# A change to a kernel

A Trainium2 kernel in raw Bass. Each change is traced through the code before it is run; then its result is given, and at the end why.

## The inputs

From the reference program:

~~~python
kernel_name = 'mk_adaln_ffn_d2_seqx_r8_e472f6'
~~~

The reference program's inputs, by name, type and shape:

~~~text
x: float32 [32, 128, 128]
cond_1024: float32 [32, 128]
L0_cond_gate_w: float32 [384, 4]
L0_cond_gate_b: float32 [4]
L0_cond_time_w: float32 [128, 8]
L0_cond_time_b: float32 [8]
L0_cond_ew1: float32 [4, 128, 512]
L0_cond_eb1: float32 [4, 512]
L0_cond_ew2: float32 [4, 512, 128]
L0_cond_eb2: float32 [4, 128]
L0_cond_sw1: float32 [128, 512]
L0_cond_sb1: float32 [512]
L0_cond_sw2: float32 [512, 128]
L0_cond_sb2: float32 [128]
L0_ffn_w_router: float32 [128, 8]
L0_ffn_w_gating: float32 [128, 8]
L0_ffn_w_gate: float32 [8, 128, 512]
L0_ffn_w_up: float32 [8, 128, 512]
L0_ffn_w_down: float32 [8, 512, 128]
L1_cond_W_router: float32 [8, 256]
L1_cond_router_bias: float32 [8]
L1_cond_s_w1: float32 [2, 256, 128]
L1_cond_s_w3: float32 [2, 256, 128]
L1_cond_s_w2: float32 [2, 128, 256]
L1_cond_r_w1: float32 [8, 128, 128]
L1_cond_r_w2: float32 [8, 128, 128]
L1_ffn_U1: float32 [128, 32]
L1_ffn_V1: float32 [32, 512]
L1_ffn_b1: float32 [512]
L1_ffn_U2: float32 [512, 32]
L1_ffn_V2: float32 [32, 128]
L1_ffn_b2: float32 [128]
~~~

## The kernel

This version passes the check below. Parts that the changes do not touch are left out, as marked.

~~~python
from contextlib import ExitStack
import concourse.bass as bass
from concourse import mybir
ALU = mybir.AluOpType
ACT = mybir.ActivationFunctionType
F32 = mybir.dt.float32
F32R = mybir.dt.float32r
AX = mybir.AxisListType.X
P = 128
NB = 32
NT = NB * P
BLK = 512
NBLK = NT // BLK
SEG = (0, 42, 86, 128)
LATE = NBLK - 3
LAG = 5
NH = LAG + 1
NS = 4
NG = 3
NZ = 4
NO = 2
WARM = 2
# ... lines 23 to 30 stand in the diff
SMALL = _at
SOON = SM["m2"][1]
AW = 1024
BW = 1536
UP = 2048
# ... lines 36 to 43 stand in the diff
NR = 3
LOW = slice(64, 96)
# ... lines 46 to 52 stand in the diff
        self.sem, self.at = sem, {}
    def add(self, key):
        self.at[key] = len(self.at) + 1
    def of(self, key):
        return self.sem, self.at[key]
def plan():
    items = []
    for blk in range(FRONT):
# ... lines 61 to 63 left out
    for blk in range(FRONT, NBLK):
        items += [Item("A", blk, 0, f, f == 3) for f in range(4)]
    for ex in range(8):
        for blk in range(NBLK):
# ... lines 68 to 83 left out
def bc(ap, axis, shape):
    return ap.unsqueeze(axis).to_broadcast(shape)
def build(nc, x_d, small_d, pack_d, wa_d, wb_d, wc_d, wf_d, scr_d, wup_d, wdown_d, out_d):
    with ExitStack() as ctx:
        def sb(name, shape, dt=F32, c=None):
            return (c or ctx).enter_context(nc.sbuf_tensor(name, shape, dt))
        def sem(name):
            return ctx.enter_context(nc.semaphore(name))
# ... lines 92 to 98 stand in the diff
        ST = sb("ST", [P, 2, BW])
        CWB = sb("CWB", [P, 2, 4 * BLK])
        HH = sb("HH", [P, NH, BLK], F32R)
        HL = sb("HL", [P, NH, BLK], F32R)
        TMP = sb("TMP", [P, 2, BLK])
# ... lines 104 to 109 left out
        small4 = sb("small4", [P, 16, 4])
        pairs = sb("pairs", [P, 2, 4, NPAIR])
        WP = sb("WP", [P, NPAIR])
        index = sb("index", [P, NGRP, 9], mybir.dt.int32)
        sc = sb("sc", [P, NB])
        q0 = sb("q0", [P, 256])
        q1 = sb("q1", [P, 128])
        q2 = sb("q2", [P, 256])
        q3 = sb("q3", [P, 256])
        q4 = sb("q4", [P, 128])
        r0 = sb("r0", [P, 32])
# ... lines 121 to 127 stand in the diff
        GWD = sb("GWD", [P, NR, DROW], F32R, actx)
        WM = sb("WM", [P, 2, BLK], F32, actx)
        actx.close()
        Hf = sb("Hf", [P, NS, BLK])
        FOLD = sb("FOLD", [P, 12, 32])
        WBH1 = sb("WBH1", [P, BW], F32R)
        WBL1 = sb("WBL1", [P, BW], F32R)
        WCH = sb("WCH", [P, UP], F32R)
        WCL = sb("WCL", [P, UP], F32R)
        V2S = sb("V2S", [P, P], F32R)
        Sg = sb("Sg", [P, NG, BLK])
        WD = sb("WD", [P, 12, 4, 32], F32R)
        V1S = sb("V1S", [P, BLK], F32R)
        U2S = sb("U2S", [P, 4, 4, 32], F32R)
        PH = sb("PH", [P, BLK], F32R)
        PS = sb("PS", [P, 2, BLK], F32R)
        QS = sb("QS", [P, BLK], F32R)
        ps = [ctx.enter_context(nc.psum_tensor(f"ps{i}", [P, BLK], F32)) for i in range(8)]
        WBH, WBL = [WBH0, WBH1], [WBL0, WBL1]
        zb, ob, ab = ps[0:NZ], ps[NZ:NZ + NO], ps[NZ + NO:8]
        def S(name):
            return sm[:, SM[name][0]:SM[name][1]]
# ... lines 150 to 152 left out
        f_x = [sem(f"f_x{i}") for i in range(NBLK)]
        f_sm, f_sm2, f_pack = sem("f_sm"), sem("f_sm2"), sem("f_pack")
# ... lines 155 to 160 left out
        f_gx, f_gu, f_gd = [[sem(f"{n}{i}") for i in range(NR)] for n in ("f_gx", "f_gu", "f_gd")]
# ... lines 162 to 165 left out
        s_z = sem("s_z")
        s_down = sem("s_down")
        s_small = sem("s_small")
        s_act = sem("s_act")
        s_prod = sem("s_prod")
        s_gated = sem("s_gated")
        s_hi_act, s_hi_dve = sem("s_hi_act"), sem("s_hi_dve")
        s_lo_dve, s_lo_pool = sem("s_lo_dve"), sem("s_lo_pool")
        s_wa_hi, s_wa_lo, s_wa0_lo = sem("s_wa_hi"), sem("s_wa_lo"), sem("s_wa0_lo")
        s_w_hi, s_w_lo, s_u2 = sem("s_w_hi"), sem("s_w_lo"), sem("s_u2")
# ... lines 176 to 181 stand in the diff
        s_chain, s_gp, s_ein, s_exp, s_q4, s_tanh = [sem(n) for n in ("s_chain", "s_gp", "s_ein", "s_exp", "s_q4",
                                                                      "s_tanh")]
        s_gw, s_wr = sem("s_gw"), sem("s_wr")
        s_seg, s_sel, s_pairs, s_index, s_wm = [sem(n) for n in ("s_seg", "s_sel", "s_pairs", "s_index", "s_wm")]
        items = plan()
        slots = len(items) + LAG + 20
        for k, it in enumerate(items):
# ... lines 189 to 191 left out
        for n, it in enumerate(real):
            it.n = n
        pos = {(it.kind, it.blk, it.ex, it.f): it for it in real}
        downs = {}
        for it in real:
# ... lines 197 to 206 left out
        def when(times, after=0):
# ... lines 208 to 237 left out
        first_load = 19
# ... lines 239 to 245 stand in the diff
        fill_b |= {first_b[ex - 1] + 2: ex for ex in range(2, 8)}
# ... lines 247 to 253 left out
        for it in real:
# ... lines 255 to 268 left out
        for it in real:
# ... lines 270 to 290 left out
        def hidden(it):
            if it.kind in "AGF":
# ... lines 293 to 299 stand in the diff
                return s_gated, n_gated[it.n]
            if it.inplace:
# ... lines 302 to 311 left out
        for it in real:
            if it.kind != "F":
                key = (it.kind, it.blk, it.ex) if it.kind in "AGB" else ("C", it.blk)
# ... lines 315 to 319 left out
        def o_free(u):
            return (s_fin, u + 1) if u < n_units_ab else (s_ps, u - n_units_ab + 1)
        t_of = {}
        for it in real:
# ... lines 324 to 330 stand in the diff
        small = Order(s_small)
# ... lines 332 to 421 left out
        def ph_free(key):
            before = [k for k, v in ph.at.items() if v == ph.at[key] - 1]
# ... lines 424 to 433 left out
        for key in st_fills[1]:
            st_count[key] += 1
        def st_split(key):
            if key[0] == "B":
# ... lines 438 to 444 stand in the diff
            for ex in range(8):
                free = pos["R", b - 1, ex, 0].k if b else done("B", 4 * (ex // 4) + 3, 7, 3)
                gate_slots.setdefault(max(scr_slots["B", b // 4], free) + 1, []).append((b, ex))
        def gate_place(ex):
# ... lines 449 to 457 stand in the diff
                wh, wl = expert_weights(0 if it.kind == "A" else it.blk % NR + 1, 0)
# ... lines 459 to 478 left out
        def result_bias(g):
            return GWD[:, g % NR, 1024:1025].bitcast(F32)
        def result_mask(g):
            return GWD[:, g % NR, 1025:DROW].bitcast(F32)
# ... lines 483 to 487 left out
        def sync_program(e):
# ... lines 489 to 501 left out
            for k in range(slots):
# ... lines 503 to 524 left out
                for i, h in spilled.get(k, []):
                    d = wdown_d if h else wup_d
                    w = (GWD if h else GWU)[:, (i - 1) % NR, 0:1024]
# ... lines 528 to 536 stand in the diff
                    e.wait_ge(s_index, 1)
                    found = []
                    for g in range(NR):
                        found.append(sources(g))
# ... lines 541 to 551 stand in the diff
                if k in load_d:
                    g = load_d[k]
                    e.wait_ge(s_fin, pos["G", g - NR, 0, 3].u + 1)
                    load_down(e, g, found[g])
                if k in fill_b:
                    ex = fill_b[k]
                    slot = ex % 2
# ... lines 559 to 574 left out
                if k in fill_c:
                    i = fill_c[k]
                    slot = i % 2
# ... lines 578 to 589 left out
                if LAG <= k < len(items) + LAG and items[k - LAG]:
                    it = items[k - LAG]
                    if it.kind == "B" and it.last and it.blk % 4 == 3 and it.ex < 7:
                        g = it.blk // 4
                        e.wait_ge(s_fin, it.u + 1)
                        src = scr_d[0, g].rearrange("(e t) k -> e (t k)", e=8)[it.ex + 1].partition_broadcast(P)
                        e.dma_start(CWB[:, g, :], src).then_inc(f_cw[g], 16)
            for b in range(NBLK):
# ... lines 598 to 619 stand in the diff
                mm = e.matmul(ps[NZ - 1][:, :], AC[:, 4 * FRONT, :], block_sums(FRONT), start=i == 0, stop=i == WARM - 1)
            mm.then_inc(s_warm, 1)
            for k in range(slots):
                if k == g_in:
                    bk = ab_bank("gl")
# ... lines 625 to 632 left out
                if k == g_sort:
                    bk = ab_bank("t")
# ... lines 635 to 639 left out
                if k == g_table:
                    bk = ab_bank("t")
                    e.wait_ge(s_pairs, 1)
                    for x in range(4):
                        mm = e.matmul(bk[:, 264:264 + NPAIR], S("sample")[0:NB, :], pairs[0:NB, 0, x, :], start=x == 0,
                                      stop=x == 3)
                    mm.then_inc(s_small, 1)
# ... lines 647 to 653 stand in the diff
                                      start=x == 0, stop=x == 3)
                    mm.then_inc(s_small, 1)
                if k == text + 2:
                    e.wait_ge(*ab_free("text"))
                    e.wait_ge(s_gp, 2)
                    e.matmul(ab_bank("text")[:, 0:256], S("ones"), q0[:, 0:256], start=True, stop=True).then_inc(
                        s_small, 1)
                if k in route_a:
                    for b in route_a[k]:
                        bk = ab_bank(("A", "half", b // 4))
# ... lines 664 to 675 left out
                if k in route_b:
                    b = route_b[k]
                    bk = ab_bank(("B", b))
# ... lines 679 to 692 left out
                if k == fold:
                    bk = ab_bank("fold")
# ... lines 695 to 701 left out
                if k in last_mm:
                    b = last_mm[k]
                    bk = ab_bank(("y", b))
# ... lines 705 to 711 left out
        def up(e, it):
            for j, z in enumerate(it.z):
                if z >= NZ:
                    e.wait_ge(*z_free(z - NZ))
                elif z == NZ - 1:
                    e.wait_ge(s_warm, 1)
                if it.kind == "F":
                    if it.f == 0:
                        e.wait_ge(s_ps, it.blk + 1)
# ... lines 721 to 735 stand in the diff
                if it.kind == "S" and it.blk == 0 and fresh:
                    e.wait_ge(*w_hi.of("v2"))
                    e.wait_ge(s_u2, 4)
                if fresh and it.kind == "A":
                    if it.blk < NBLK - 2:
                        e.wait_ge(s_x_hi, it.blk + 1)
# ... lines 742 to 753 left out
                if fresh and it.kind == "A":
                    if it.blk == 0:
                        e.wait_ge(s_x_lo0, 1)
                    elif it.blk < NBLK - 2:
# ... lines 758 to 763 stand in the diff
                    e.wait_ge(s_b_lo, it.blk + 1)
                e.matmul(o, wh, tokens(it, 1), start=False, stop=True).then_inc(s_z, 1)
        def down(e, it):
            hs, n = it.n % NH, it.cols
            if it.kind in "SRF":
                bk = q_bank(it.blk) if it.kind == "F" else ob[it.u % NO]
# ... lines 770 to 782 left out
            bk = ob[it.u % NO]
# ... lines 784 to 801 left out
        def scalar_program(e):
# ... lines 803 to 813 left out
            for k in range(slots):
                if k == g_exp:
                    e.wait_ge(s_ein, 1)
                    e.activation(small4[0:NB, 5, :], small4[0:NB, 4, :], ACT.Exp).then_inc(s_exp, 1)
# ... lines 818 to 824 stand in the diff
                    u = q2[:, 0:256].rearrange("p (t c e) -> p t c e", c=2, e=8)
# ... lines 826 to 840 left out
                if k in low_rank:
                    b = low_rank[k]
                    e.wait_ge(s_down, pos["R", b, 7, 0].n + 1)
                    if ph_free(("P", b)):
                        e.wait_ge(*ph_free(("P", b)))
                    e.activation(PH[:, :], ob[pos["R", b, 7, 0].u % NO][:, :], ACT.Copy).then_inc(s_ph, 1)
                if k in read_q:
                    b = read_q[k]
# ... lines 849 to 854 stand in the diff
                    e.wait_ge(s_z, z + 1)
                    if it.kind in "AGF":
                        if not it.inplace:
                            e.wait_ge(*lo[it.n - NS])
                        if it.kind == "F":
                            bias = col("b1", it.f)
                        elif it.kind == "A":
                            bias = col("sb1", it.f)
# ... lines 863 to 869 stand in the diff
                    else:
                        if sg_free(it):
                            e.wait_ge(*sg_free(it))
                        e.activation(Sg[:, it.n % NG, :], zb[z % NZ][:, :], ACT.Silu).then_inc(s_act, 1)
                if 1 <= k <= len(items) and items[k - 1] and items[k - 1].hi_act:
                    it = items[k - 1]
                    e.wait_ge(*hidden(it))
                    if it.n >= NH:
                        e.wait_ge(s_down, it.n - NH + 1)
                    e.activation(HH[:, it.n % NH, 0:it.cols], hidden_place(it), ACT.Copy).then_inc(s_hi_act, 1)
                for it in read.get(k, ()):
                    if it.kind == "A" and it.blk < FRONT:
# ... lines 882 to 889 stand in the diff
                n_chain[0] += 1
                i.then_inc(s_chain, 1)
            def after():
                e.wait_ge(s_chain, n_chain[0])
            def gates(k):
                bk, bj = ab_bank("gl"), ab_bank("t")
# ... lines 896 to 904 stand in the diff
                    xv = XT[:, :, :].rearrange("p k n -> p (k n)").rearrange("p (b t) -> p b t", t=P)
                    if i == 0:
                        for b in range(4 * h, 4 * h + 4):
                            e.wait_ge(f_x[b], 16)
# ... lines 909 to 918 left out
                    e.scalar_tensor_tensor(out=sc[:, :], in0=sc[:, :], scalar=1.0, in1=S("cond"), op0=ALU.add,
                                           op1=ALU.mult).then_inc(s_gp, 1)
                if k == text:
                    e.tensor_tensor(q0[:, 0:256].rearrange("p (b e) -> p b e", e=8), bc(S("cond"), 2, [P, NB, 8]),
                                    bc(S("wrt"), 1, [P, NB, 8]), ALU.mult).then_inc(s_gp, 1)
# ... lines 924 to 949 left out
                if k == g_top:
# ... lines 951 to 960 left out
                    link(e.tensor_reduce(one(6), rank2, AX, ALU.max))
                    after()
# ... lines 963 to 987 stand in the diff
                    after()
                    e.tensor_tensor(pairs[0:NB, 0, :, :], bc(S("slot")[0:NB, :], 1, shape), bc(key, 2, shape),
                                    ALU.is_equal).then_inc(s_pairs, 1)
# ... lines 991 to 1007 left out
                if k == g_gate + 1:
                    shape = [NB, 4, NPAIR]
                    after()
                    e.wait_ge(s_pairs, 1)
# ... lines 1012 to 1047 stand in the diff
                u = q2[:, 0:256].rearrange("p (t c e) -> p t c e", c=2, e=8)
                w = q3[:, 0:256].rearrange("p (t c e) -> p t c e", c=2, e=8)
# ... lines 1050 to 1083 left out
                    e.tensor_copy(q3[:, 0:P], ab_bank(("A", "turn", g))[:, 0:P]).then_inc(s_ab, 1)
            def choose(g, k):
                s3 = [P, 16, 8]
                s, sel, rk = pick_place(g)
                hot = q1[:, 0:128].rearrange("p (t e) -> p t e", e=8)
# ... lines 1089 to 1147 left out
            def finish(it):
                bk = ob[it.u % NO]
                e.wait_ge(s_down, it.n + 1)
                if it.kind == "A":
                    e.wait_ge(*acc_done(NGRP - 1))
                    e.scalar_tensor_tensor(out=block_sums(it.blk), in0=bk[:, :], scalar=col("sb2"),
                                           in1=block_sums(it.blk), op0=ALU.add, op1=ALU.add).then_inc(s_fin, 1)
                    return
                t = t_of[it.kind, it.blk, it.ex]
# ... lines 1157 to 1168 stand in the diff
                    if g == 0 and it.ex == 0:
                        e.wait_ge(f_first[it.blk], 16)
                    elif it.blk % 4 == 0:
# ... lines 1172 to 1185 stand in the diff
                    b = split_a[k]
                    e.wait_ge(s_a_hi, b + 1)
                    e.tensor_tensor(XL[:, b, :], block_sums(b), XH[:, b, :].bitcast(F32), ALU.subtract).then_inc(
# ... lines 1189 to 1192 left out
                    e.tensor_copy(LR[:, 16 * g:16 * g + 16, :], ab_bank(("A", "half", g))[:, 0:256].rearrange(
                        "p (t e) -> p t e", e=16)).then_inc(s_ab, 1)
# ... lines 1195 to 1252 left out
                    e.scalar_tensor_tensor(out=PS[:, b % 2, :], in0=PH[:, :].bitcast(F32), scalar=col("m2"),
                                           in1=ob[pos["R", b, 7, 0].u % NO][:, :], op0=ALU.mult,
                                           op1=ALU.add).then_inc(s_ps, 1)
# ... lines 1256 to 1260 left out
                    e.scalar_tensor_tensor(out=QS[:, :], in0=PH[:, :].bitcast(F32), scalar=col("m2"),
                                           in1=q_bank(b)[:, :], op0=ALU.mult, op1=ALU.add).then_inc(s_ab, 1)
# ... lines 1263 to 1277 left out
                if k < len(items) and items[k] and items[k].kind == "R":
# ... lines 1279 to 1281 left out
                    e.wait_ge(*lo[it.n - NS])
                    e.tensor_tensor(Hf[:, it.n % NS, :], zb[it.z[0] % NZ][:, :], gate_place(it.ex),
# ... lines 1284 to 1290 stand in the diff
                            e.wait_ge(s_down, it.n - NH + 1)
                        e.tensor_copy(h, f).then_inc(s_hi_dve, 1)
                    if not it.lo_pool:
                        e.wait_ge(*hi[it.n])
                        e.tensor_tensor(l, f, h.bitcast(F32), ALU.subtract).then_inc(s_lo_dve, 1)
# ... lines 1296 to 1298 left out
        def gpsimd_program(e):
            e.memset(AC[:, 4 * FRONT:4 * FRONT + 4, :], 0.0).then_inc(s_zero, 1)
            e.memset(AC[:, 4 * FRONT + 4:NB + 4, :], 0.0).then_inc(s_zero, 1)
            e.wait_ge(s_wa_hi, 2)
# ... lines 1303 to 1309 stand in the diff
                    c = slice(h * 512, h * 512 + 512)
                    wh, wl = expert_weights(i, h)
                    e.wait_ge(f_st[1] if i == 1 else f_wa[i], 16)
                    if i > NR:
                        e.wait_ge(f_wex[i - NR - 1], 32)
                    e.tensor_copy(wh, stage_a[i][:, c]).then_inc(s_wa_hi, 1)
                    e.wait_ge(s_wa_hi, 2 * i + h + 1)
# ... lines 1317 to 1326 stand in the diff
                    e.wait_ge(*w_hi.of(("B", ex, j)))
                    e.tensor_tensor(WBL[ex % 2][:, c], ST[:, ex % 2, c], WBH[ex % 2][:, c].bitcast(F32),
                                    ALU.subtract).then_inc(s_w_lo, 1)
# ... lines 1330 to 1343 left out
                if k == folded + 1:
# ... lines 1345 to 1349 left out
                    e.tensor_tensor(WD[:, :, 3, :], FOLD[:, :, :], WD[:, :, 0, :].bitcast(F32),
# ... lines 1351 to 1365 stand in the diff
                    e.tensor_tensor(HL[:, it.n % NH, :], Hf[:, it.n % NS, :], HH[:, it.n % NH, :].bitcast(F32),
                                    ALU.subtract).then_inc(s_lo_pool, 1)
                for it in read.get(k, ()):
                    if it.kind == "G":
                        t = t_of["G", it.blk, 0]
# ... lines 1371 to 1377 stand in the diff
                        t = t_of["B", it.blk, it.ex]
                        e.wait_ge(s_fin, it.u + 1)
                        e.wait_ge(*acc_done(t - 1))
                        e.tensor_tensor(XT[:, it.blk, :], XT[:, it.blk, :], TMP[:, t % 2, :], ALU.add).then_inc(
# ... lines 1382 to 1384 left out
        def _(e):
            sync_program(e)
        @block.tensor
        def _(e):
            tensor_program(e)
        @block.scalar
        def _(e):
            scalar_program(e)
        @block.vector
        def _(e):
            vector_program(e)
        @block.gpsimd
        def _(e):
            gpsimd_program(e)
def kernel(**inputs):
# ... lines 1400 to 1407 left out
    def cols(v):
        return v.reshape(-1, P).T
    def every(v):
        return np.broadcast_to(v.reshape(1, -1), (P, v.size))
    x = a["x"][:, perm, :].reshape(NT, P).T
    part = np.arange(P)[:, None] // 32
    wr = a["L1_cond_W_router"]
    small = {
        "gw": rows(a["L0_cond_gate_w"]), "tw": a["L0_cond_time_w"], "wrx": wr[:, :P].T, "wrt": wr[:, P:].T,
        "rw": np.concatenate([a["L0_ffn_w_router"], a["L0_ffn_w_gating"]], 1),
        "gb": every(a["L0_cond_gate_b"]), "tb": every(a["L0_cond_time_b"]), "rb": every(a["L1_cond_router_bias"]),
# ... lines 1419 to 1426 stand in the diff
        "ident": np.eye(P, dtype=f32), "ones": np.ones((P, P), f32),
    }
    small = np.concatenate([small[n] for n in SM], 1)
# ... lines 1430 to 1462 left out
~~~

## The check

Each version is built for the chip and then run in the instruction-level simulator with its race detector on. The run must end, and the outputs must be finite and agree with the reference within bounds. A version can fail by a data race, a semaphore race, a deadlock, NaN or inf, wrong values, a read of memory that it has not written, or a refusal by the build. The simulator fills memory that was never written with NaN and refuses most reads of bytes that still belong to an earlier tile. The race detector takes semaphore waits and drains, with what follows from them, as order. Queue order serves between TensorE's matmuls and transposes, except in the row-tile case below; on another engine it does not order a compute instruction's write after an earlier compute instruction's read, whatever the distance. It also counts as data races, when nothing orders them, two engines on one PSUM bank and 32-partition quadrant, reads included; two matmuls from different row tiles of one tiling mode into one bank and quadrant; and two Pool instructions in which different Q7 cores both read or both write the same 16 partitions, the cores being counted from each operand's start partition. A wait on an engine's compute instruction covers its earlier compute instructions. Most reads of SBUF or PSUM bytes last written under another tensor's name are refused, padding included.

## Change 1, to the kernel above

~~~diff
--- before.py
+++ after.py
@@ -23,8 +23,8 @@
 SM = {}
 _at = 0
 for _name, _n in [("gw", 12), ("tw", 8), ("wrx", 8), ("wrt", 8), ("rw", 16), ("gb", 4), ("tb", 8), ("rb", 8),
-                  ("sb1", 4), ("sb2", 1), ("b1", 4), ("b2", 1), ("cond", 32), ("desc8", 8), ("four", 32),
-                  ("tri4", 16), ("group", 19), ("m2", 1), ("slot", 76), ("tri32", 32), ("sample", 128),
+                  ("sb1", 4), ("sb2", 1), ("b1", 4), ("b2", 1), ("cond", 32), ("desc8", 8),
+                  ("group", 13), ("m2", 1), ("slot", 68), ("upto", 160), ("tri32", 32), ("sample", 128),
                   ("ident", 128), ("ones", 128)]:
     SM[_name] = (_at, _at + _n)
     _at += _n
@@ -36,8 +36,14 @@
 DN = 1536
 FW = 1184
 BIG = 3e38
-NGRP = 19
-NPAIR = 4 * NGRP
+FULL, HALVES = 13, 8
+NGRP = FULL + HALVES
+NPAIR = 4 * FULL + 2 * HALVES
+def group_order():
+    full = [(4 * i, 4, i) for i in range(FULL)]
+    half = [(4 * FULL + 2 * i, 2, FULL + i) for i in range(HALVES)]
+    return [(full if c == "F" else half).pop(0) for c in "FFFHFHFFHFHFFHFHFHFFH"]
+GROUPS = group_order()
 FRONT = 6
 UROW = 1024 + 4
 DROW = 1024 + 1 + P
@@ -46,7 +52,7 @@
 class Item:
     def __init__(self, kind, blk, ex, f, last):
         self.kind, self.blk, self.ex, self.f, self.last = kind, blk, ex, f, last
-        self.cols = BLK
+        self.cols = GROUPS[blk][1] * P if kind == "G" else BLK
         self.inplace = kind in "AG" or (kind == "F" and blk >= LATE and f % 2 == 1)
 class Order:
     def __init__(self, sem):
@@ -92,7 +98,7 @@
         XT = sb("XT", [P, NBLK, BLK])
         XHL = sb("XHL", [P, NBLK, 2, BLK], F32R)
         XH, XL = XHL[:, :, 0, :], XHL[:, :, 1, :]
-        XS = XHL[:, :, :, :].rearrange("p b a (s t) -> p (b a s t)", t=P).rearrange("p (s a t) -> p s a t", a=2, t=P)
+        XSAMPLE = XT[:, :, :].rearrange("p b n -> p (b n)").rearrange("p (s t) -> p s t", t=P)
         sm = sb("sm", [P, SMALL])
         WBH0 = sb("WBH0", [P, BW], F32R)
         WBL0 = sb("WBL0", [P, BW], F32R)
@@ -121,7 +127,8 @@
         r1 = sb("r1", [P, 32])
         r2 = sb("r2", [P, 32])
         actx = ctx.enter_context(ExitStack())
-        GX = sb("GX", [P, NR, 4, 2, P], F32R, actx)
+        GX = sb("GX", [P, NR, BLK], F32, actx)
+        GHL = sb("GHL", [P, 2, 2, BLK], F32R, actx)
         AC = sb("AC", [P, NB + 4, P], F32, actx)
         WAS = sb("WAS", [P, 2, 2, 512], F32R, actx)
         GWU = sb("GWU", [P, NR, UROW], F32R, actx)
@@ -176,6 +183,7 @@
         s_fold, s_wd = sem("s_fold"), sem("s_wd")
         s_x_hi, s_x_lo0, s_x_lo, s_x_end = sem("s_x_hi"), sem("s_x_lo0"), sem("s_x_lo"), sem("s_x_end")
         s_a_hi, s_a_lo = sem("s_a_hi"), sem("s_a_lo")
+        s_g_hi, s_g_lo = sem("s_g_hi"), sem("s_g_lo")
         s_b_hi, s_b_lo = sem("s_b_hi"), sem("s_b_lo")
         s_fin, s_acc = sem("s_fin"), sem("s_acc")
         s_ab, s_ph, s_ps = sem("s_ab"), sem("s_ph"), sem("s_ps")
@@ -239,7 +247,9 @@
         split_x = {0: (2, 3), 7: (4,), 15: (5,)}
         g_in, g_best, g_top, g_exp, g_sort, g_key, g_pairs = 9, 10, 11, 12, 13, 14, 15
         g_table, g_gate, g_index, g_gates, g_weight = 17, 16, 18, 20, 21
-        split_end = {8: 6, 12: 7}
+        split_end = {pos["G", 2, 0, 0].k: (6, 0), pos["G", 2, 0, 2].k: (6, 1), pos["G", 6, 0, 0].k: (7, 0),
+                     pos["G", 6, 0, 2].k: (7, 1)}
+        split_g = {pos["G", g - 1, 0, 1].k if g else pos["G", 0, 0, 0].k - 1: g for g in range(NGRP)}
         first_b = [pos["B", 0, ex, 0].k for ex in range(8)]
         text = first_b[2]
         fill_b = {pos["G", 8, 0, 0].k: 0, first_b[0] + LAG + 10: 1}
@@ -293,7 +303,7 @@
                 return s_act, it.n + 1
             return (s_gated, n_gated[it.n]) if it.kind == "R" else (s_prod, n_prod[it.n])
         def hidden_place(it):
-            return zb[it.z[0] % NZ][:, :] if it.inplace else Hf[:, it.n % NS, :]
+            return zb[it.z[0] % NZ][:, 0:it.cols] if it.inplace else Hf[:, it.n % NS, :]
         def z_free(z):
             it, j = z_users[z]
             if it.kind == "R":
@@ -324,7 +334,7 @@
             if it.kind in "GB" and it.last:
                 t_of[it.kind, it.blk, it.ex] = len(t_of)
         def acc_done(t):
-            return s_acc, 4 * (t + 1) if t < NGRP else 3 * NGRP + t + 1
+            return s_acc, sum(GROUPS[g][1] for g in range(min(t + 1, NGRP))) + max(0, t + 1 - NGRP)
         def acc_a(b):
             return acc_done(NGRP - 1) if b < FRONT else (s_fin, pos["A", b, 0, 3].u + 1)
         ab_of, ab_done = {}, Order(s_ab)
@@ -438,7 +448,8 @@
                 return w_lo.of(("B", key[1], 2))
             return [w_lo.of(("C", 0, 512)), w_lo.of(("C", 1, 512)), small.of("fold"), w_hi.of("v2")][key[1]]
         last_a = pos["A", NBLK - 1, 0, 3].n + 1
-        load_x = {pos["G", g - NR, 0, 3].k + 1: g for g in range(NR, NGRP)}
+        load_x = {pos["G", g - NR, 0, 1].k: g for g in range(NR, NGRP)}
+        load_u = {pos["G", g - NR, 0, 3].k + 1: g for g in range(NR, NGRP)}
         load_d = {pos["G", g - NR, 0, 3].k + LAG + 1: g for g in range(NR, NGRP)}
         gate_slots = {}
         for b in range(NBLK):
@@ -449,9 +460,9 @@
             return CWB[:, ex // 4, (ex % 4) * BLK:(ex % 4) * BLK + BLK]
         stage_a = [ST[:, 0, 0:AW], ST[:, 1, 0:AW], CWB[:, 0, 0:AW], CWB[:, 0, AW:2 * AW], CWB[:, 1, 0:AW]]
         def tokens(it, part):
-            if it.kind == "G":
-                return GX[:, it.blk % NR, :, part, :]
-            return XS[:, 4 * it.blk:4 * it.blk + 4, part, :] if it.kind == "A" else XHL[:, it.blk, part, :]
+            return GHL[:, it.blk % 2, part, 0:it.cols] if it.kind == "G" else XHL[:, it.blk, part, :]
+        def tokens_loaded(g):
+            return f_gx[g % NR], 16 * sum(GROUPS[i][1] for i in range(g % NR, g + 1, NR))
         def up_weights(it, j):
             if it.kind in "AG":
                 a = it.f * P
@@ -528,9 +539,8 @@
                     e.wait_ge(s_wa_lo, 2 * i + h)
                     e.dma_start(d[i - 1, :, 0:1024], w.bitcast(F32)).then_inc(f_wex[i - 1], 16)
                 if k == first_load:
-                    e.wait_ge(s_x_hi, NBLK - 2)
-                    e.wait_ge(s_x_lo, NBLK - 3)
-                    e.wait_ge(s_x_end, 4)
+                    for b in range(NBLK):
+                        e.wait_ge(f_x[b], 16)
                     for i in range(4):
                         e.wait_ge(f_wex[i], 32)
                     e.wait_ge(f_pack, 32)
@@ -541,11 +551,15 @@
                         load_up(e, g, found[g])
                         load_tokens(e, g, found[g])
                         load_down(e, g, found[g])
+                    e.wait_ge(s_index, 2)
                     found.append(sources(NR))
                 if k in load_x:
                     g = load_x[k]
+                    e.wait_ge(s_g_lo, g - NR + 1)
+                    load_tokens(e, g, found[g])
+                if k in load_u:
+                    g = load_u[k]
                     e.wait_ge(s_act, pos["G", g - NR, 0, 3].n + 1)
-                    load_tokens(e, g, found[g])
                     load_up(e, g, found[g])
                     if g + 1 < NGRP:
                         found.append(sources(g + 1))
@@ -598,22 +612,21 @@
                 e.wait_ge(f_out[b], 16)
         def indices(engine, g, a, b, most):
             _, v = nc.values_load_multi_w_load_instructions(
-                index[0:1, g, a:b], engines=(engine,), min_val=0, max_val=most,
+                index[0:1, GROUPS[g][2], a:b], engines=(engine,), min_val=0, max_val=most,
                 skip_runtime_bounds_check_because="the table counts 32 samples and 4 experts and is clamped")
             return v
         def sources(g):
-            return indices(mybir.EngineType.SP, g, 0, 4, NB - 1) + indices(mybir.EngineType.SP, g, 4, 5, 3)
+            return indices(mybir.EngineType.SP, g, 0, GROUPS[g][1], NB - 1) + indices(mybir.EngineType.SP, g, 4, 5, 3)
         def load_tokens(e, g, v):
-            for j in range(4):
-                e.dma_start(GX[:, g % NR, j, :, :].bitcast(F32).rearrange("p a t -> p (a t)"),
-                            XS[:, bass.ds(v[j], 1), :, :].bitcast(F32).rearrange("p s a t -> p (s a t)")).then_inc(
-                                f_gx[g % NR], 16)
+            for j in range(GROUPS[g][1]):
+                e.dma_start(GX[:, g % NR, j * P:j * P + P],
+                            XSAMPLE[:, bass.ds(v[j], 1), :].rearrange("p s t -> p (s t)")).then_inc(f_gx[g % NR], 16)
         def load_up(e, g, v):
             e.dma_start(GWU[:, g % NR, :].bitcast(F32),
-                        wup_d[bass.ds(v[4], 1)].rearrange("x p n -> (x p) n")).then_inc(f_gu[g % NR], 16)
+                        wup_d[bass.ds(v[-1], 1)].rearrange("x p n -> (x p) n")).then_inc(f_gu[g % NR], 16)
         def load_down(e, g, v):
             e.dma_start(GWD[:, g % NR, :].bitcast(F32),
-                        wdown_d[bass.ds(v[4], 1)].rearrange("x p n -> (x p) n")).then_inc(f_gd[g % NR], 16)
+                        wdown_d[bass.ds(v[-1], 1)].rearrange("x p n -> (x p) n")).then_inc(f_gd[g % NR], 16)
         def tensor_program(e):
             e.wait_ge(s_zero, 1)
             for i in range(WARM):
@@ -647,7 +660,7 @@
                 if k == g_gates:
                     bk = ab_bank("t")
                     e.wait_ge(*small.of("table"))
-                    e.wait_ge(s_index, 1)
+                    e.wait_ge(s_index, 2)
                     e.wait_ge(s_pairs, 2)
                     for x in range(4):
                         mm = e.matmul(bk[:, 264 + NPAIR:264 + 2 * NPAIR], S("ones")[0:NB, :], pairs[0:NB, 1, x, :],
@@ -721,15 +734,13 @@
                     e.matmul(zb[z % NZ][:, :], V1S[:, it.f * P:it.f * P + P], PS[:, it.blk % 2, :], start=True,
                              stop=True).then_inc(s_z, 1)
                     continue
-                o = zb[z % NZ][:, :]
-                if it.kind in "AG":
-                    o = o.rearrange("p (s t) -> p s t", t=P)
+                o = zb[z % NZ][:, 0:it.cols]
                 wh, wl = up_weights(it, j)
                 fresh = it.f == 0 and j == 0 and it.ex == 0
                 if it.kind == "A" and it.blk == 0 and it.f == 0:
                     e.wait_ge(s_wa_hi, 1)
                 if it.kind == "G" and it.f == 0:
-                    e.wait_ge(f_gx[it.blk % NR], 64 * (it.blk // NR + 1))
+                    e.wait_ge(s_g_hi, it.blk + 1)
                     e.wait_ge(f_gu[it.blk % NR], 16 * (it.blk // NR + 1))
                 if it.kind == "B" and it.blk == 0 and it.f == 0:
                     e.wait_ge(*w_hi.of(("B", it.ex, j)))
@@ -758,6 +769,8 @@
                         e.wait_ge(s_x_lo, it.blk)
                     else:
                         e.wait_ge(s_x_end, 2 * it.blk - 10)
+                if fresh and it.kind == "G":
+                    e.wait_ge(s_g_lo, it.blk + 1)
                 if fresh and it.kind == "B":
                     e.wait_ge(s_a_lo, it.blk + 1)
                 if fresh and it.kind == "S":
@@ -818,7 +831,7 @@
                 if k in split_a:
                     b = split_a[k]
                     e.wait_ge(*acc_a(b))
-                    e.wait_ge(s_z, pos["G", NGRP - 1, 0, 3].z[0] + 1 if b < FRONT else pos["A", b, 0, 3].z[0] + 1)
+                    e.wait_ge(s_z, pos["A", b, 0, 3].z[0] + 1)
                     e.activation(XH[:, b, :], block_sums(b), ACT.Copy).then_inc(s_a_hi, 1)
                 if k in exp_a:
                     g = exp_a[k]
@@ -849,6 +862,13 @@
                     e.wait_ge(s_down, pos["F", b, 0, 3].n + 1)
                     e.wait_ge(*ph_free(("Q", b)))
                     e.activation(PH[:, :], q_bank(b)[:, :], ACT.Copy).then_inc(s_ph, 1)
+                if k in split_g:
+                    g = split_g[k]
+                    c = slice(0, GROUPS[g][1] * P)
+                    e.wait_ge(*tokens_loaded(g))
+                    if g >= 2:
+                        e.wait_ge(s_z, pos["G", g - 2, 0, 3].z[0] + 1)
+                    e.activation(GHL[:, g % 2, 0, c], GX[:, g % NR, c], ACT.Copy).then_inc(s_g_hi, 1)
                 if k < len(items) and items[k]:
                     it = items[k]
                     z = it.z[0]
@@ -863,7 +883,7 @@
                         else:
                             bias = biases(it.blk)[:, it.f:it.f + 1]
                             e.wait_ge(f_gu[it.blk % NR], 16 * (it.blk // NR + 1))
-                        e.activation(hidden_place(it), zb[z % NZ][:, :], ACT.Gelu_apprx_tanh,
+                        e.activation(hidden_place(it), zb[z % NZ][:, 0:it.cols], ACT.Gelu_apprx_tanh,
                                      bias=bias).then_inc(s_act, 1)
                     elif it.kind == "R":
                         e.activation(zb[z % NZ][:, :], zb[z % NZ][:, :], ACT.Gelu).then_inc(s_act, 1)
@@ -882,8 +902,6 @@
                         e.wait_ge(s_down, it.n + 1)
                         e.activation(block_sums(it.blk), ob[it.u % NO][:, :], ACT.Identity,
                                      bias=col("sb2")).then_inc(s_fin, 1)
-        def xs(b):
-            return XT[:, b, :].rearrange("p (s t) -> p s t", t=P)
         def vector_program(e):
             n_chain = [0]
             def link(i):
@@ -896,9 +914,12 @@
                 v = lambda i: bk[0:NB, 4 * i:4 * i + 4]
                 u = lambda i: small4[0:NB, i, :]
                 one = lambda i: small4[0:NB, 8 + i // 4, i % 4:i % 4 + 1]
-                mod, hot, sel, nq, first, wgt, key = small4[0:NB, 0:2, :], u(2), u(3), u(6), u(7), v(22), v(23)
+                mod, hot, sel, wgt, key = small4[0:NB, 0:2, :], u(2), u(3), v(22), v(23)
                 logit, scaled, shifted, prob, rank1, rest, rank2, both = [v(i) for i in (4, 5, 6, 10, 11, 12, 13, 14)]
                 diff, ex = u(4), u(5)
+                spare4 = small4[0:NB, 11:16, :].rearrange("p a b -> p (a b)")
+                fours, twos, full, most, room, at4 = [spare4[:, a:b] for a, b in ((0, 5), (5, 10), (10, 14), (14, 18))] + [
+                    u(6), u(7)]
                 desc = S("desc8")[0:NB, 4:8]
                 if 2 <= k <= 7:
                     h, i = (k - 2) // 3, (k - 2) % 3
@@ -963,25 +984,45 @@
                     e.scalar_tensor_tensor(out=sel, in0=rank2, scalar=one(6), in1=hot, op0=ALU.is_equal,
                                            op1=ALU.add).then_inc(s_sel, 1)
                 if k == g_key:
-                    more = pairs[0:NB, 0, 0, 0:32].rearrange("p (e j) -> p e j", j=8)
-                    upto = bk[0:NB, 64:80].rearrange("p (e j) -> p e j", j=4)
+                    shape = [NB, 5, 4, 8]
+                    more = pairs[0:NB, 0, :, :].rearrange("p x s -> p (x s)")[:, 0:160].rearrange(
+                        "p (a e j) -> p a e j", a=5, e=4)
+                    upto = S("upto")[0:NB, :].rearrange("p (a e j) -> p a e j", a=5, e=4)
+                    count, rank = bj[0:NB, 260:264], bj[0:NB, 256:260]
+                    odd, left, low, at2, end = [v(i) for i in (24, 25, 26, 27, 28)]
+                    def before(out, number):
+                        wide = bc(bc(number, 1, [NB, 5, 4]), 3, shape)
+                        link(e.tensor_tensor(more, wide, upto, ALU.is_gt))
+                        after()
+                        link(e.tensor_reduce(out, more.rearrange("p a e j -> p a (e j)"), AX, ALU.add))
+                        after()
+                    e.wait_ge(f_sm2, 16)
                     e.wait_ge(*small.of("sort"))
-                    link(e.tensor_tensor(more, bc(bj[0:NB, 260:264], 2, [NB, 4, 8]),
-                                         S("four")[0:NB, :].rearrange("p (e j) -> p e j", j=8), ALU.is_gt))
-                    after()
-                    link(e.tensor_reduce(nq, more, AX, ALU.add))
-                    after()
-                    link(e.tensor_tensor(upto, S("tri4")[0:NB, :].rearrange("p (e j) -> p e j", j=4),
-                                         bc(nq, 1, [NB, 4, 4]), ALU.mult))
-                    after()
-                    link(e.tensor_reduce(v(20), upto, AX, ALU.add))
-                    after()
-                    link(e.tensor_tensor(first, v(20), nq, ALU.subtract))
-                    after()
-                    link(e.scalar_tensor_tensor(out=v(21), in0=first, scalar=4.0, in1=bj[0:NB, 256:260], op0=ALU.mult,
+                    before(fours, count)
+                    link(e.tensor_tensor(full, fours[:, 1:5], fours[:, 0:4], ALU.subtract))
+                    link(e.tensor_scalar(room, fours[:, 0:4], -1.0, float(FULL), ALU.mult, ALU.add))
+                    link(e.tensor_scalar(odd, count, 2.0, 3.0, ALU.mult, ALU.add))
+                    after()
+                    link(e.scalar_tensor_tensor(out=most, in0=room, scalar=0.0, in1=full, op0=ALU.max, op1=ALU.min))
+                    link(e.scalar_tensor_tensor(out=at4, in0=fours[:, 0:4], scalar=4.0, in1=rank, op0=ALU.mult,
                                                 op1=ALU.add))
                     after()
-                    link(e.tensor_tensor(key, v(21), sel, ALU.mult))
+                    link(e.scalar_tensor_tensor(out=left, in0=most, scalar=-8.0, in1=odd, op0=ALU.mult, op1=ALU.add))
+                    link(e.scalar_tensor_tensor(out=end, in0=most, scalar=4.0, in1=rank, op0=ALU.mult, op1=ALU.is_ge))
+                    link(e.scalar_tensor_tensor(out=low, in0=most, scalar=-4.0, in1=rank, op0=ALU.mult, op1=ALU.add))
+                    after()
+                    before(twos, left)
+                    link(e.scalar_tensor_tensor(out=at2, in0=twos[:, 0:4], scalar=2.0, in1=low, op0=ALU.mult, op1=ALU.add))
+                    after()
+                    link(e.scalar_tensor_tensor(out=at4, in0=at4, scalar=float(4 * FULL), in1=at2, op0=ALU.subtract,
+                                                op1=ALU.subtract))
+                    after()
+                    link(e.tensor_tensor(at4, at4, end, ALU.mult))
+                    after()
+                    link(e.scalar_tensor_tensor(out=key, in0=at2, scalar=float(4 * FULL), in1=at4, op0=ALU.add,
+                                                op1=ALU.add))
+                    after()
+                    link(e.tensor_tensor(key, key, sel, ALU.mult))
                 if k == g_pairs:
                     shape = [NB, 4, NPAIR]
                     e.wait_ge(f_sm2, 16)
@@ -1012,36 +1053,40 @@
                     e.tensor_tensor(pairs[0:NB, 1, :, :], pairs[0:NB, 0, :, :], bc(wgt, 2, shape),
                                     ALU.mult).then_inc(s_pairs, 1)
                 if k == g_gate + 1:
-                    shape = [1, NGRP, 4]
                     past = q1[0:1, 0:4 * NGRP].rearrange("p (g e) -> p g e", e=4)
-                    link(e.tensor_tensor(past, bc(bk[0:1, 80:84], 1, shape), bc(S("group")[0:1, :], 2, shape),
-                                         ALU.is_le))
+                    for a, n, upto in ((0, FULL, fours), (FULL, HALVES, twos)):
+                        shape = [1, n, 4]
+                        link(e.tensor_tensor(past[:, a:a + n, :], bc(upto[0:1, 1:5], 1, shape),
+                                             bc(S("group")[0:1, 0:n], 2, shape), ALU.is_le))
                     after()
                     link(e.tensor_reduce(q1[0:1, 100:100 + NGRP], past, AX, ALU.add))
                     after()
                     link(e.tensor_scalar(index[0:1, :, 4], q1[0:1, 100:100 + NGRP], 3.0, None, ALU.min))
                 if k == g_index:
-                    table = bj[0:1, 264:264 + NPAIR].rearrange("p (g s) -> p g s", s=4)
                     e.wait_ge(*small.of("table"))
-                    after()
-                    link(e.tensor_scalar(index[0:1, :, 0:4], table, float(NB), float(NB - 1), ALU.add, ALU.min))
-                    after()
-                    spare = q1[0:1, 0:NPAIR].rearrange("p (g s) -> p g s", s=4)
-                    link(e.scalar_tensor_tensor(out=spare, in0=table, scalar=0.0, in1=bc(S("group")[0:1, 0:4], 1, [1, NGRP, 4]),
-                                                op0=ALU.is_equal, op1=ALU.mult))
-                    after()
-                    e.scalar_tensor_tensor(out=index[0:1, :, 5:9], in0=table, scalar=float(NB), in1=spare, op0=ALU.add,
-                                           op1=ALU.add).then_inc(s_index, 1)
+                    for a, n, m, r in ((0, FULL, 4, 0), (4 * FULL, HALVES, 2, FULL)):
+                        table = bj[0:1, 264 + a:264 + a + n * m].rearrange("p (g s) -> p g s", s=m)
+                        after()
+                        link(e.tensor_scalar(index[0:1, r:r + n, 0:m], table, float(NB), float(NB - 1), ALU.add, ALU.min))
+                        spare = q1[0:1, a:a + n * m].rearrange("p (g s) -> p g s", s=m)
+                        link(e.scalar_tensor_tensor(out=spare, in0=table, scalar=0.0,
+                                                    in1=bc(S("group")[0:1, 0:m], 1, [1, n, m]), op0=ALU.is_equal,
+                                                    op1=ALU.mult))
+                        after()
+                        e.scalar_tensor_tensor(out=index[0:1, r:r + n, 5:5 + m], in0=table, scalar=float(NB), in1=spare,
+                                               op0=ALU.add, op1=ALU.add).then_inc(s_index, 1)
                 if k == g_weight:
                     e.wait_ge(*small.of("gates"))
                     e.tensor_copy(WP[:, :], bj[:, 264 + NPAIR:264 + 2 * NPAIR]).then_inc(s_ab, 1)
                 if k in split_end:
-                    b = split_end[k]
-                    e.wait_ge(f_x[b], 16)
-                    e.tensor_copy(XS[:, 4 * b:4 * b + 4, 0, :], xs(b)).then_inc(s_x_end, 1)
-                    e.wait_ge(s_x_end, 2 * b - 11)
-                    e.tensor_tensor(XS[:, 4 * b:4 * b + 4, 1, :], xs(b), XS[:, 4 * b:4 * b + 4, 0, :].bitcast(F32),
-                                    ALU.subtract).then_inc(s_x_end, 1)
+                    b, part = split_end[k]
+                    if part == 0:
+                        e.wait_ge(f_x[b], 16)
+                        e.tensor_copy(XH[:, b, :], XT[:, b, :]).then_inc(s_x_end, 1)
+                    else:
+                        e.wait_ge(s_x_end, 2 * b - 11)
+                        e.tensor_tensor(XL[:, b, :], XT[:, b, :], XH[:, b, :].bitcast(F32), ALU.subtract).then_inc(
+                            s_x_end, 1)
             def soft(g, k):
                 v = LR[:, 16 * g:16 * g + 16, :].rearrange("p t (c e) -> p t c e", c=2)
                 s4 = [P, 16, 2, 8]
@@ -1157,12 +1202,13 @@
                 if t >= 2:
                     e.wait_ge(*acc_done(t - 2))
                 if it.kind == "G":
+                    n = it.cols
                     if it.blk == 0:
                         e.wait_ge(s_fin, FRONT)
                     e.wait_ge(f_gd[it.blk % NR], 16 * (it.blk // NR + 1))
                     e.wait_ge(s_wm, it.blk + 1)
-                    e.scalar_tensor_tensor(out=TMP[:, t % 2, :], in0=bk[:, :], scalar=result_bias(it.blk),
-                                           in1=WM[:, it.blk % 2, :], op0=ALU.add, op1=ALU.mult).then_inc(s_fin, 1)
+                    e.scalar_tensor_tensor(out=TMP[:, t % 2, 0:n], in0=bk[:, 0:n], scalar=result_bias(it.blk),
+                                           in1=WM[:, it.blk % 2, 0:n], op0=ALU.add, op1=ALU.mult).then_inc(s_fin, 1)
                 else:
                     g = it.blk // 4
                     q = CWB[:, g, (it.blk % 4) * BLK:(it.blk % 4) * BLK + BLK]
@@ -1172,14 +1218,14 @@
                         e.wait_ge(f_cw[g], 16 * (it.ex + g))
                     e.tensor_tensor(TMP[:, t % 2, :], bk[:, :], q, ALU.mult).then_inc(s_fin, 1)
             e.wait_ge(f_x[0], 16)
-            e.tensor_copy(XS[:, 0:4, 0, :], xs(0)).then_inc(s_x_hi, 1)
+            e.tensor_copy(XH[:, 0, :], XT[:, 0, :]).then_inc(s_x_hi, 1)
             e.wait_ge(s_x_hi, 1)
-            e.tensor_tensor(XS[:, 0:4, 1, :], xs(0), XS[:, 0:4, 0, :].bitcast(F32), ALU.subtract).then_inc(s_x_lo0, 1)
+            e.tensor_tensor(XL[:, 0, :], XT[:, 0, :], XH[:, 0, :].bitcast(F32), ALU.subtract).then_inc(s_x_lo0, 1)
             e.wait_ge(s_wa_hi, 1)
             wh, wl = expert_weights(0, 0)
             e.tensor_tensor(wl, stage_a[0][:, 0:512], wh.bitcast(F32), ALU.subtract).then_inc(s_wa0_lo, 1)
             e.wait_ge(f_x[1], 16)
-            e.tensor_copy(XS[:, 4:8, 0, :], xs(1)).then_inc(s_x_hi, 1)
+            e.tensor_copy(XH[:, 1, :], XT[:, 1, :]).then_inc(s_x_hi, 1)
             for k in range(slots):
                 gates(k)
                 if k in split_a:
@@ -1284,7 +1330,8 @@
                                     ALU.mult).then_inc(s_gated, 1)
                 if 1 <= k <= len(items) and items[k - 1]:
                     it = items[k - 1]
-                    h, f, l = HH[:, it.n % NH, :], hidden_place(it), HL[:, it.n % NH, :]
+                    c = slice(0, it.cols)
+                    h, f, l = HH[:, it.n % NH, c], hidden_place(it), HL[:, it.n % NH, c]
                     if not it.hi_act:
                         e.wait_ge(*hidden(it))
                         if it.n >= NH:
@@ -1303,7 +1350,7 @@
             wh, wl = expert_weights(0, 1)
             e.tensor_tensor(wl, stage_a[0][:, 512:AW], wh.bitcast(F32), ALU.subtract).then_inc(s_wa_lo, 1)
             e.wait_ge(s_x_hi, 2)
-            e.tensor_tensor(XS[:, 4:8, 1, :], xs(1), XS[:, 4:8, 0, :].bitcast(F32), ALU.subtract).then_inc(s_x_lo, 1)
+            e.tensor_tensor(XL[:, 1, :], XT[:, 1, :], XH[:, 1, :].bitcast(F32), ALU.subtract).then_inc(s_x_lo, 1)
             for k in range(slots):
                 if k in split_wa:
                     i, h = split_wa[k]
@@ -1317,10 +1364,9 @@
                     e.tensor_tensor(wl, stage_a[i][:, c], wh.bitcast(F32), ALU.subtract).then_inc(s_wa_lo, 1)
                 for b in split_x.get(k, ()):
                     e.wait_ge(f_x[b], 16)
-                    e.tensor_copy(XS[:, 4 * b:4 * b + 4, 0, :], xs(b)).then_inc(s_x_hi, 1)
+                    e.tensor_copy(XH[:, b, :], XT[:, b, :]).then_inc(s_x_hi, 1)
                     e.wait_ge(s_x_hi, b + 1)
-                    e.tensor_tensor(XS[:, 4 * b:4 * b + 4, 1, :], xs(b), XS[:, 4 * b:4 * b + 4, 0, :].bitcast(F32),
-                                    ALU.subtract).then_inc(s_x_lo, 1)
+                    e.tensor_tensor(XL[:, b, :], XT[:, b, :], XH[:, b, :].bitcast(F32), ALU.subtract).then_inc(s_x_lo, 1)
                 if k in split_wb:
                     ex, j = split_wb[k]
                     c = slice(j * 512, j * 512 + 512)
@@ -1351,15 +1397,24 @@
                                     ALU.subtract).then_inc(s_wd, 1)
                 if LAG <= k < len(items) + LAG and items[k - LAG] and items[k - LAG].kind == "G" and items[k - LAG].f == 1:
                     g = items[k - LAG].blk
-                    shape = [P, 4, P]
+                    first, n, _ = GROUPS[g]
+                    shape = [P, n, P]
                     if g == 0:
                         e.wait_ge(*ab_done.of("t"))
                     if g >= 2:
                         e.wait_ge(s_fin, pos["G", g - 2, 0, 3].u + 1)
                     e.wait_ge(f_gd[g % NR], 16 * (g // NR + 1))
-                    e.tensor_tensor(WM[:, g % 2, :].rearrange("p (s t) -> p s t", t=P), bc(result_mask(g), 1, shape),
-                                    bc(WP[:, 4 * g:4 * g + 4], 2, shape), ALU.mult).then_inc(s_wm, 1)
-                    v = indices(mybir.EngineType.Pool, g, 5, 9, NB + 3)
+                    e.tensor_tensor(WM[:, g % 2, 0:n * P].rearrange("p (s t) -> p s t", t=P),
+                                    bc(result_mask(g), 1, shape), bc(WP[:, first:first + n], 2, shape),
+                                    ALU.mult).then_inc(s_wm, 1)
+                    v = indices(mybir.EngineType.Pool, g, 5, 5 + n, NB + 3)
+                if k in split_g:
+                    g = split_g[k]
+                    c = slice(0, GROUPS[g][1] * P)
+                    e.wait_ge(*tokens_loaded(g))
+                    e.wait_ge(s_g_hi, g + 1)
+                    e.tensor_tensor(GHL[:, g % 2, 1, c], GX[:, g % NR, c], GHL[:, g % 2, 0, c].bitcast(F32),
+                                    ALU.subtract).then_inc(s_g_lo, 1)
                 if 1 <= k <= len(items) and items[k - 1] and items[k - 1].lo_pool:
                     it = items[k - 1]
                     e.wait_ge(*hi[it.n])
@@ -1371,7 +1426,7 @@
                         e.wait_ge(s_fin, it.u + 1)
                         if t:
                             e.wait_ge(*acc_done(t - 1))
-                        for j in range(4):
+                        for j in range(GROUPS[it.blk][1]):
                             acc = AC[:, bass.ds(v[j], 1), :].rearrange("p s t -> p (s t)")
                             e.tensor_tensor(acc, acc, TMP[:, t % 2, j * P:j * P + P], ALU.add).then_inc(s_acc, 1)
                     if it.kind == "B":
@@ -1419,8 +1474,8 @@
         "sb1": cols(a["L0_cond_sb1"]),
         "sb2": cols(a["L0_cond_sb2"]), "b1": cols(a["L1_ffn_b1"]), "b2": cols(a["L1_ffn_b2"]),
         "cond": a["cond_1024"].T,
-        "desc8": every(np.arange(8, 0, -1, dtype=f32)), "tri4": every(np.tril(np.ones((4, 4), f32))),
-        "four": every(np.tile(np.arange(0, 32, 4, dtype=f32), 4)), "group": every(np.arange(NGRP, dtype=f32)),
+        "desc8": every(np.arange(8, 0, -1, dtype=f32)), "group": every(np.arange(FULL, dtype=f32)),
+        "upto": every(np.where(np.arange(4)[:, None] < np.arange(5)[:, None, None], np.arange(3, 35, 4), 999).astype(f32)),
         "slot": every(np.arange(1, NPAIR + 1, dtype=f32)), "tri32": np.pad(np.triu(np.ones((NB, NB), f32)), [(0, P - NB), (0, 0)]),
         "sample": np.repeat(np.arange(P, dtype=f32)[:, None] - NB, P, 1),
         "m2": -(part == 1).astype(f32),
~~~

### Trace

1. Hunks in order.
- `SM`: drops `four`, `tri4`; `group` 13, `slot` 68, new `upto` 160.
- `GROUPS`: 13 full and 8 half groups, NGRP 21, NPAIR 68. `Item.cols` is 256 or 512.
- `XS` goes. `XSAMPLE` views XT, GX becomes plain F32, GHL is new, with `s_g_hi`/`s_g_lo`.
- `split_end`, `split_g`, `load_x`/`load_u`, `tokens_loaded`, `acc_done` change.
- Sync waits, `load_tokens`, PE waits for G, ACT `split_g`, the `split_a` wait.
- DVE `g_key`, group table, `g_index`, `split_end`; `finish`, HH/HL slices.
- Pool WM width, `split_g`, the accumulation loop; host constants.

2. Capacity of the groups. The slot budget fits 64 pairs (two experts per sample, from `rank1`, `rank2`). With floor(count/4) fulls capped at 13: 16 fulls leave 12 pairs, 6 halves; 15 fulls with remainders 1,1,1,1 give 4+4=8 halves; 14 with 3,3,1,1 give 6+2=8; 13 with 3,3,3,3 give 8. Never above 8.

3. `upto`. `(4,1) < (5,1,1)` with `(8,)` gives 5x4x8 = 160, the declared width. `count > 3+4j` counts floor(count/4); row a sums experts below a. `odd = 2*count+3`, `left = odd-8*most`; `left > 3+4j` means remaining > 2j, so ceil(remaining/2). The constant 999 is never exceeded.

4. Key. `end = 4*most >= rank`. `at4 = 4*before+rank`, then minus 52 minus `at2`, times `end`; `key = at2+52+at4`. For end=1 this is the full position, for end=0 it is 52+2*twos+low. With `slot` starting at 1 and an inclusive triangle, ranks start at 1. Positions match `GROUPS` first values 4i and 52+2i, which WP also uses.

5. Are two PSUM inputs given to one DVE instruction? The Trainium skill's PSUM page says the second is read as zeros. PSUM operands: `count`, `rank`, `odd`, `left`, `low`, `at2`, `end`, `key`. Pairings: wide(PSUM) with `upto`(SBUF); fours/rank; most/odd; most/rank twice; twos/low; at4/at2; at4/end; at2/at4; key/sel. One PSUM input each. v(28) ends at column 116.

6. Ordering in `g_key`. `more` is written, waited, reduced, waited. The second `before(twos, left)` starts after an `after()`, so its write follows the earlier reduce. `most` and `at4` read `room`, `full`, `fours` after an `after()`. `before` takes 160 elements of a 272-element row. `spare4` is rows 11 to 15 and uses 18 of 20. Whether hidden lines use `one(12)` or above is not shown; the printed one is `one(6)`, row 9. `upto` lies past `m2`, and the added `e.wait_ge(f_sm2, 16)` covers its load.

7. Group table. `past` is 84 wide and the sums sit at 100:121 of 128. Uncapped `fours` compared with g<13 gives the right expert; `twos` likewise. `index` rows 0:13 and 13:21. SP at slot 19 waits s_index 1 and reads rows 0,1,2 (order "FFF"), columns 0:5, all written before an `after()` that precedes the first increment. It then waits 2 before `sources(3)`. PE waits 2 before the gates matmul writes bank "t" columns 332:400, so table reads are over. Pool waits `ab_done.of("t")`; the printed `g_weight` copy, if it is the last "t" reader, follows that matmul. Spare entries give 32+j, at most 35, inside AC's 36.

8. Is second-pass scratch raced? `spare` is q1[0:52], then q1[52:68], disjoint; the second pass opens with `after()`, which covers the first pass's links. Closed.

9. GX ring. Group 3: SP at G0 f1 waits `s_g_lo >= 1`. Pool reached that after `s_g_hi >= 1`, so both readers of GX[0] are done. A middle trip: group 10 waits s_g_lo 8, for group 7, same slot 1. Last: group 20 waits 18, for group 17, slot 2. `found[g+1]` is appended in `load_u[g]` at G(g-3) f3+1, which is before `load_x[g+1]` at G(g-2) f1, since f0 comes between.

10. `tokens_loaded`. Order FFFHFHFF: slot 0 has groups 0(4),3(2),6(4), so waits of 64, 96, 160. Each is the full total issued, and the next load on that semaphore is issued only after Pool passed it. No partial count can satisfy it.

11. GHL ring. ACT writes g%2 after `s_z` of G(g-2) f3. PE matmuls complete in order, so all reads are done; Pool's read of the high part precedes because PE waited s_g_lo. Pool's low write follows s_g_hi g+1. PE waits s_g_hi and, as `fresh`, s_g_lo before the matmul with `tokens(it, 1)`.

12. Could this deadlock? ACT at slot G(g-1) f1 needs z of G(g-2) and tokens loaded at G(g-3) f1. Pool there needs the tokens loaded, ACT's copy and earlier finishes. PE needs the pair at G g f0, three slots later. For g=0 the slot is one before G0, at least 23 with six A blocks before it; SP's load at 19 needs earlier weight splits. `load_d` waits on the finish of the group three before the one it loads. No cycle.

13. Dropped waits. `split_a` no longer waits on `s_z` for the last group's up matmul. Its write to XH[b] had the DMA token loads as readers; these now read XT. A's own reads are covered by `pos["A", b, 0, 3].z[0] + 1`. SP now waits every `f_x[b]`, so XT is loaded. The printed XT write, B's accumulation, comes after G's matmuls, hence after the DMAs.

14. `split_end`: block 6 increments 1 then waits 1, block 7 increments 3 then waits 3; PE asks 2 and 4. A 6 and 7 come after G.

15. Accumulation. `acc_done(20)` = 52+16 = 68, and B's first is 69. Pool issues n increments per group. WM, TMP, zb, HH and HL use `cols`; `lo_pool` cannot hold for an in-place PSUM source. Lines 784 to 801 of `down` are left out, though `n = it.cols` is already there.

16. Space. The early region is 6144+8192+18432+8192+12336+13836+4096 = 71228 bytes against 63488 for the later overlay, so growth is 2048 plus 176 (392-256-32+72). Printed base tensors come to 129972, total 201200 of about 212,800. Six tensor lines are unseen; about 11,600 bytes remain for them, so the full total cannot be formed. Overlays: Hf and FOLD fall on GX and GHL, dead after G20's matmuls; Sg now begins on WAS, whose A readers precede any B result on PE. WBH1 and WBL1 cover fewer AC rows than before.

17. Nothing found fails. The riskiest new access is the GHL overwrite, closed by `e.wait_ge(s_z, pos["G", g - 2, 0, 3].z[0] + 1)`. Residual risk lies in unseen space and scratch rows. The forecast is a pass.

Verdict before the run: it passes the check (chance of passing: 82 in 100).

### Result

The version failed with a data race.

~~~text
RaceCondition: Single-core race (core 0)
WRITE(Sg) without proper synchronization with prior op READ(WAS) which is PE instruction #734, but this WRITE is only synchronized with PE instructions through #729.
Prior Instruction I-2578 :  PE Matmult out=[dt.float32@ps4_set:[[512, 128], [1, 512]]] in=[dt.float32r@HH_set+2048:[[3072, 128], [1, 512]], dt.float32r@WAS_set+1536:[[2048, 128], [1, 128]]] start_tensor_calc=False stop_tensor_calc=False tile_size=(128, 128) tile_position=(0, 0) 
Current Instruction I-8011 : ACT Activation wait:S[s_z]>=119 out=[dt.float32@Sg_set:[[1536, 128], [1, 512]]] in=[dt.float32@ps2_set:[[512, 128], [1, 512]], 0, 1, 0] func=ActivationFunctionType.Silu  update:S[s_act]++1
~~~

## Trying a fix

ACT's Silu into Sg[:, 0], which waits for s_z >= 119, overwrites WAS[:, 1, 1], which PE #734 still reads; the wait covers PE only through #729. The change shrinks GX from 12288 to 6144 bytes and adds 8192 for GHL, so AC and everything after it move up 2048. WAS now occupies bytes 32768:40960 of the shared region, while Sg still starts at 38912, formerly the end of WAS. A and G give 116 up results, so 119 marks B's second item; the last A down comes LAG slots after its up, hence later. Step 16 took the opposite order. Sg must leave WAS. A 2048-byte gap before Hf restores every overlay offset against AC, WAS, GWU, GWD and WM, without a wait that would hold ACT back. A gap before Sg alone would leave WBH1 to WCL shifted.

~~~diff
--- before.py
+++ after.py
@@ -136,4 +136,5 @@
         WM = sb("WM", [P, 2, BLK], F32, actx)
         actx.close()
+        GAP = sb("GAP", [P, BLK])
         Hf = sb("Hf", [P, NS, BLK])
         FOLD = sb("FOLD", [P, 12, 32])
~~~

Sg starts at 40960, exactly where WAS ends, and every late tensor keeps its earlier offset from AC onward. The late region grows from 63488 to 65536 bytes, still below the early region's 71228, so the peak does not rise. Hf and FOLD end at 11776, inside GX and GHL, whose readers precede B's up results through s_g_hi, s_g_lo and PE order. The remaining risk is a later fault, or a left-out wait, that this stop hid. Chance of passing: 87 in 100.

The patched version passed the check.

The pass confirms that moving the late tensors up by 2048 bytes removes the race, and the check found no further fault; the patched version was not run on a chip. The patch cures the fault with no added wait. It gives up 2048 late bytes and no part of the change. `WBH1` still covers the end of `GHL`, which the forecast left out.

## Why change 1 failed

A write on one engine must be ordered after every earlier reader of the same bytes on another, here a lagged down matmul; the race detector checks this. Before the change no wait gave that order: `Sg` merely began where `WAS` ended. The Trainium skill's architecture page calls unsynchronised access by parallel engines a real hazard, so a chip could use Silu results as weights. It was not run there.

The trace in hindsight. Step 16 went wrong. It found the overlap, "Sg now begins on WAS", and closed it with "whose A readers precede any B result on PE". That assumed the order without running the slots.

The printed `LAG = 5` and the recurring `items[k - LAG]` suggest that down matmuls lag. The PE lines that issue them are left out; the message bears the lag out, since the down matmul #734 comes after #729, the last that the wait covers. The ACT wait `e.wait_ge(s_z, z + 1)` follows up matmuls only, and `sg_free` applies only where it exists. Running the first B items by hand puts their up matmuls ahead of the last A downs.

The same step gave both region totals but did not list the start offsets on each side of the change. It named only `Hf` and `FOLD` as falling on `GX` and `GHL`, although `WBH1` covers the rest of `GHL`, as it still does in the patched version. Step 17 then named the `GHL` overwrite as the riskiest access, while the new `Sg` overlap was the one without an order.

To carry over. When a change resizes tensors in a region that later tensors reuse, compute each overlay's start and end before and after. For each new overlap, check that the writer is ordered after every earlier access to those bytes, lagged readers included, and not just after the instruction that feeds the writer.
